# A change to a kernel

A Trainium2 kernel in raw Bass. Each change is traced through the code before it is run; then its result is given, and at the end why.

## The inputs

From the reference program:

~~~python
kernel_name = 'mk_vit_tower_d1_tok_img768_r4_5d4c5c'
~~~

The reference program's inputs, by name, type and shape:

~~~text
x: float32 [16, 3, 112, 112]
L0_tok_conv1_w: float32 [64, 3, 3, 3]
L0_tok_conv1_b: float32 [64]
L0_tok_gn1_g: float32 [64]
L0_tok_gn1_b: float32 [64]
L0_tok_rconv1_w: float32 [64, 64, 3, 3]
L0_tok_rconv1_b: float32 [64]
L0_tok_gn2_g: float32 [64]
L0_tok_gn2_b: float32 [64]
L0_tok_rconv2_w: float32 [64, 64, 3, 3]
L0_tok_rconv2_b: float32 [64]
L0_tok_proj_w: float32 [192, 64, 16, 16]
L0_tok_proj_b: float32 [192]
L0_tok_row_emb: float32 [256, 192]
L0_tok_col_emb: float32 [256, 192]
L0_attn_Wqkv: float32 [192, 576]
L0_attn_bqkv: float32 [576]
L0_attn_Wproj: float32 [192, 192]
L0_attn_bproj: float32 [192]
L0_ffn_gumbel_weights: float32 [3]
L0_ffn_n1l_g: float32 [192]
L0_ffn_n1l_b: float32 [192]
L0_ffn_n1s_g: float32 [192]
L0_ffn_n1s_b: float32 [192]
L0_ffn_w_qkv: float32 [192, 576]
L0_ffn_w_proj: float32 [192, 192]
L0_ffn_b_proj: float32 [192]
L0_ffn_n2l_g: float32 [192]
L0_ffn_n2l_b: float32 [192]
L0_ffn_n2s_g: float32 [192]
L0_ffn_n2s_b: float32 [192]
L0_ffn_w_fc1: float32 [192, 768]
L0_ffn_b_fc1: float32 [768]
L0_ffn_w_fc2: float32 [768, 192]
L0_ffn_b_fc2: float32 [192]
~~~

## The kernel

This version passes the check below. Parts that the changes do not touch are left out, as marked.

~~~python
import concourse.bass as bass
from concourse import mybir
from contextlib import ExitStack
import numpy as np
F32, F16 = mybir.dt.float32, mybir.dt.float16
ALU, ACT = mybir.AluOpType, mybir.ActivationFunctionType
B, C, P, CH, E = 16, 3, 16, 64, 192
HP = 7
ROWS = B * HP
NPAT = ROWS * HP
SL, WD = 9, 18
PAD = SL * WD
HALF = 8 * P
U = 8
Q = 4
UNITS = NPAT // U
GU = 14
GROUPS = UNITS // GU
G = GU * U
FU = E // U
RUN = (U - 1) * PAD + 8 * WD + P
PLANE = (NPAT + 2 * U + 1) * PAD
# ... lines 23 to 25 left out
TR = 55
DENSE = SL * P
NCH = 6
CHN = [22, 22, 21, 21, 21, 21]
CHS = [sum(CHN[:c]) for c in range(NCH)]
WCH = max(CHN)
W1_READY = W_READY = 9
class Chain:
    def __init__(self, eng, sem, base):
        self.eng, self.sem, self.at = eng, sem, base
    def did(self, ins):
        ins.then_inc(self.sem, 1)
# ... lines 38 to 44 stand in the diff
        def sb(name, shape, dt=F32):
            return ctx.enter_context(nc.sbuf_tensor("sb_" + name, shape, dt))
        def sem(name):
            return ctx.enter_context(nc.semaphore(name))
        whi = sb("whi", [128, HALF, E], F16)
        wlo = sb("wlo", [128, 2, WCH, E], F16)
        arena = sb("arena", [128, 2, 2 * G * HALF], F16)
        g2 = arena[:, :, :].rearrange("p b (h g n) -> p b h g n", h=2, g=G)
        f32q = sb("f32q", [128, U * DENSE])
        g1f = f32q[:, 0:U * HALF].rearrange("p (g n) -> p g n", g=U)
        ghl = [sb(f"ghl_{i}", [128, 2, U * PAD], F16) for i in range(2)]
        g2f = sb("g2f", [128, U, HALF])
# ... lines 57 to 67 left out
        gsc = [sb(f"gsc_{s}", [128, w]) for s, w in enumerate(wide)]
        gsh = [sb(f"gsh_{s}", [128, w]) for s, w in enumerate(wide)]
        wid = sb("wid", [128, 2, 3, U])
        eps = sb("eps", [128, 2, U])
# ... lines 72 to 77 stand in the diff
        xhl = b0[0:ROWS, n:n + 12 * 7 * PAD].rearrange("p (q n) -> p q n", q=12)
        n += 12 * 7 * PAD
        fws = b0[:, n:n + 1536].rearrange("p (h t m) -> p h t m", h=2, t=6)
        n += 1536
        tws = b0[:, n:n + 2 * TR].rearrange("p (h m) -> p h m", h=2)
        n += 2 * TR
# ... lines 84 to 86 left out
        wlst = b1[:, 0:HALF * E].rearrange("p (n e) -> p n e", n=HALF)
        stage = [f32q[:, :], b1[:, HALF * E:HALF * E + 2 * U * DENSE].bitcast(F32)]
        wv = wlo[0:TR, :, :, :].rearrange("p a b c -> p (a b c)").bitcast(F32)
        tev = [wv[:, i * U * DENSE:(i + 1) * U * DENSE].rearrange("p (e n) -> p e n", e=U) for i in range(2)]
        wst = whi[:, 0:24, :].rearrange("p a c -> p (a c)").bitcast(F32)
        rst32, fst32 = wst[:, 0:768], wst[:, 768:1536]
        tst32, w1st32 = wst[:, 1536:1536 + TR], wst[0:KC, 1600:1728]
# ... lines 94 to 101 left out
        s_wld, s_xld, s_wprep, s_w1s = sem("weights_loaded"), sem("x_loaded"), sem("weights_prepared"), sem("w1_placed")
        s_cst, s_xvar, s_xstd, s_xz, s_xhl, s_xch = (sem("constants"), sem("x_var"), sem("x_std"), sem("x_zeroed"),
                                               sem("x_split"), sem("x_chain"))
        s_scr, s_zero, s_padz = sem("x_stored"), sem("zero_tile"), sem("pads_zeroed")
        s_wid = sem("parameters_widened")
        s_pld = [sem(f"proj_loaded{i}") for i in range(2)]
        s_psp, s_fold, s_tps = sem("proj_split"), sem("fold_done"), sem("t_done")
        s_whi, s_wlo, s_tev = sem("w_hi"), sem("w_lo_done"), sem("t_evacuated")
        s_ts = [sem(f"t_stored{i}") for i in range(2)]
        s_wst = sem("w_lo_stored")
        s_wch = [sem(f"w_chunk{i}") for i in range(2)]
        s_im = [sem(f"im_loaded{i}") for i in range(2)]
        s_c1, s_rc = sem("conv1_done"), sem("rconv_done")
        s_ms, s_st, s_rd = ([sem(f"{n}{s}") for s in (1, 2)] for n in ("moments", "group_means", "means_read"))
        s_dch, s_pch, s_sh = ([sem(f"{n}{s}") for s in (1, 2)] for n in ("dve_chain", "pool_chain", "affine"))
# ... lines 117 to 122 stand in the diff
            with eng.Fori(0, (GROUPS - 1) // 2) as i:
                group(2 * i + 1, 1, False)
                group(2 * i + 2, 0, False)
        def over_units(eng, g, pair, first):
            pair(g * GU, 0, first)
            with eng.Fori(1, GU // 2) as j:
                pair(g * GU + 2 * j, j, False)
        @block.sync
        def _(sp):
# ... lines 132 to 137 left out
            def load_proj(n, p):
                sp.dma_start(stage[p], a["proj"][:, bass.ds(n * (U * DENSE), U * DENSE)]).then_inc(s_pld[p], 16)
# ... lines 140 to 145 left out
            def fold_io(i, p, last):
                n = 2 * i + p
                if not last:
                    sp.wait_ge(s_psp, 2 * n + 2)
                    load_proj(n + 2, p)
                sp.wait_ge(s_tev, 3 * n + 3)
                sp.dma_start(bass.AP(tensor=ts.tensor, offset=n * (U * TR * DENSE),
                                     ap=[[DENSE, TR], [TR * DENSE, U], [1, DENSE]]),
                             tev[p][:, :, :]).then_inc(s_ts[p], 16)
            with sp.Fori(0, 3) as i:
                for p in range(2):
                    fold_io(i, p, False)
            sp.wait_ge(s_xch, 42)
            for c in range(C):
                sp.dma_start(xs.rearrange("(r w) (c n) -> r c w n", w=7, c=C)[:, c], xt[:, c]).then_inc(s_scr, 16)
            sp.wait_ge(s_xhl, 13)
            for h in range(2):
                sp.dma_start(bass.AP(tensor=scr, offset=h * 6 * PLANE, ap=[[7 * PAD, ROWS], [PLANE, 6], [1, 7 * PAD]]),
                             xhl[:, 6 * h:6 * h + 6, :]).then_inc(s_scr, 16)
            sp.wait_ge(s_zero, 1)
# ... lines 166 to 180 stand in the diff
                                 bass.AP(tensor=scr, offset=u * (U * PAD) + kx,
                                         ap=[[PLANE, 12], [WD, 2], [1, RUN]])).then_inc(s_im[p], 16)
# ... lines 183 to 188 stand in the diff
                             wlod.ap()[:, CHS[c] * E:(CHS[c] + CHN[c]) * E]).then_inc(s_wch[c % 2], 16)
            def group(g, b, first):
                if not first:
                    sp.wait_ge(s_wst, 16)
                for j in range(GU // 2):
                    for p in range(2):
                        u = g * GU + 2 * j + p
                        sp.wait_ge(s_c1, 2 * u + 3)
                        load_im(u + 2, p)
                    if not first and j < NCH:
                        load_chunk(g, j)
# ... lines 200 to 215 stand in the diff
            gp.memset(half_neg[:, :], -0.5).then_inc(s_cst, 1)
            gp.memset(half_pos[:, :], 0.5).then_inc(s_cst, 1)
            gp.memset(eps[:, 0, :], 0.0).then_inc(s_cst, 1)
            gp.memset(eps[:, 1, :], EPS * WS * WS).then_inc(s_cst, 1)
# ... lines 220 to 255 left out
        def _(act):
            def fold_step(i, p, first):
# ... lines 258 to 263 left out
                if not first:
                    act.wait_ge(s_ts[p], 16 * i)
# ... lines 266 to 303 left out
            act.sem_inc(s_g2, 4)
# ... lines 305 to 310 left out
        def _(pe):
# ... lines 312 to 328 left out
            def fold_step(i, p, first):
                n = 2 * i + p
                pe.wait_ge(s_psp, 2 * n + 2)
                for q in range(2):
                    if not first:
                        pe.wait_ge(s_wlo, 2 * (n - 2) + q + 1)
# ... lines 335 to 349 left out
            def conv1(q, p):
                v = im[p][:, :].rearrange("p (g r w) -> p g r w", g=U, r=SL)
                nc.tensor.matmul(c1[q][:, :], w1s[:, :], v[:, q * Q:q * Q + Q, 0:8, 0:P], start=True, stop=True)
                nc.tensor.matmul(c1[q][0:CH, :].rearrange("p (g n) -> p g n", g=Q)[:, :, 0:P], w1s[:, 0:CH],
                                 v[:, q * Q:q * Q + Q, 8, 0:P], start=True, stop=True).then_inc(s_c1, 1)
# ... lines 355 to 367 left out
            def chunk_waits(g, c):
# ... lines 369 to 371 left out
                pe.wait_ge(s_wch[c % 2], 16 * ((NCH // 2) * (g - 1) + c // 2 + 1))
            def emit(u, q, p, g, b, first, im_count, s_idx=None):
# ... lines 374 to 378 left out
                if s_idx is not None and s_idx >= 4:
# ... lines 380 to 382 left out
                    lo, hi = (CHS[c] + (CHN[c] * (part + x)) // 4 for x in range(2))
# ... lines 384 to 387 left out
                if last is not None and part == 3:
                    last.then_inc(s_pj if c == NCH - 1 else s_pc, 1)
                    if c == NCH - 1:
                        pe.sem_inc(s_pc, 1)
# ... lines 392 to 412 left out
            pe.sem_inc(s_c1, 1)
            pe.sem_inc(s_pc, 2)
            pe.sem_inc(s_pj, 1)
            pe.wait_ge(s_w1s, 32)
            pe.wait_ge(s_im[0], 96)
            pe.wait_ge(s_tev, 3 * FU)
            pe.wait_ge(s_wlo, 2 * FU)
# ... lines 420 to 428 left out
            for c in range(NCH):
                chunk_waits(GROUPS, c)
                last = run(project(0, CHS[c], CHS[c] + CHN[c]))
                last.then_inc(s_pj if c == NCH - 1 else s_pc, 1)
        @block.vector
        def _(dve):
# ... lines 435 to 438 left out
            v.tensor_tensor(tst32[:, TR - 1:TR], par[:, 0:1], par[:, 6:7], ALU.add).then_inc(s_wprep, 1)
            dve.wait_ge(s_wprep, 1)
            n = 1
            for src, dst in ((rst32, rws), (fst32, fws), (tst32, tws), (w1st32, w1hl)):
                hi, lo = (dst[:, k].rearrange("p a b -> p (a b)") if len(dst.shape) == 4 else dst[:, k, :] for k in range(2))
                v.tensor_scalar(hi, src, WS, None, ALU.mult).then_inc(s_wprep, 1)
                dve.wait_ge(s_wprep, n + 1)
                v.scalar_tensor_tensor(lo, src, WS, hi, ALU.mult, ALU.subtract).then_inc(s_wprep, 1)
                n += 2
            assert n == W1_READY == W_READY
            def proj_split(i, p, first):
# ... lines 450 to 453 left out
                hi, lo = (ghl[p][:, h, :].rearrange("p (r w) -> p r w", w=WD)[:, :, 1:17] for h in range(2))
                src = stage[p].rearrange("p (r w) -> p r w", w=P)
                v.tensor_scalar(hi, src, WS, None, ALU.mult).then_inc(s_psp, 1)
                dve.wait_ge(s_psp, 2 * n + 1)
                v.scalar_tensor_tensor(lo, src, WS, hi, ALU.mult, ALU.subtract).then_inc(s_psp, 1)
            def w_lo(i, p):
                n = 2 * i + p
                for q in range(2):
                    dve.wait_ge(s_whi, 2 * n + q + 1)
                    sl = bass.ds(n * U + q * Q, Q)
                    v.scalar_tensor_tensor(wlst[:, :, sl].rearrange("p n e -> p e n"),
                                           rc[p][q][:, :].rearrange("p (e n) -> p e n", e=Q), 1.0 / WS,
                                           whi[:, :, sl].rearrange("p n e -> p e n"), ALU.mult,
                                           ALU.subtract).then_inc(s_wlo, 1)
# ... lines 468 to 486 left out
            v.tensor_scalar(xsd[:, 2, :], xsd[:, 1, :], 1e-6, float(P) ** 0.5, ALU.add, ALU.mult).then_inc(s_xvar, 1)
# ... lines 488 to 496 left out
            for q in range(6):
                c, pr = q // 2, q % 2
                src = xt[:, c].rearrange("p w (r k j) -> p w r k j", k=2, j=P)[:, :, :, pr, :]
                dst = [xhl[:, 6 * h + q, :].rearrange("p (w r j) -> p w r j", w=7, r=SL)[:, :, 1:9, 1:17]
                       for h in range(2)]
                v.tensor_copy(dst[0], src).then_inc(s_xhl, 1)
                dve.wait_ge(s_xhl, 2 * q + 2)
                v.tensor_tensor(dst[1], src, dst[0], ALU.subtract).then_inc(s_xhl, 1)
# ... lines 505 to 520 left out
            dve.wait_ge(s_tps, FU)
            dve.wait_ge(s_padz, 3)
            dve.wait_ge(s_scr, 16 * 8)
            v.sem_inc(s_rd[0], 1)
            v.sem_inc(s_rd[1], 1)
            v.sem_inc(s_pjr, 1)
            v.sem_inc(s_sp2, 2)
            def channel_stats(stage_, s, n0, src, at):
                for m in range(Q):
                    v.bn_stats(bn6[s][:, at + m, :], src[:, m * HALF:(m + 1) * HALF]).then_inc(s_dch[stage_], 1)
            def moments(stage_, s, n0):
# ... lines 532 to 538 left out
                v.scalar_tensor_tensor(ms[s][:, 1, :, :], b6[:, :, :, 2], 2.0 / HALF, ms[s][:, 1, :, :], ALU.mult,
                                       ALU.add).then_inc(s_ms[stage_], 1)
            def read_means(stage_, s, n):
                dve.wait_ge(s_st[stage_], n + 1)
                v.tensor_tensor(mst[s][:, :, :], st[:, 0:2 * wide[s]].rearrange("p (a b) -> p a b", a=2),
                                eps[:, :, 0:wide[s]], ALU.add).then_inc(s_rd[stage_], 1)
            def split1(k, q, p):
                dve.wait_ge(s_g1, k + 1)
                src = g1f[:, q * Q:q * Q + Q, :].rearrange("p g (r w) -> p g r w", w=P)
                hi, lo = (ghl[p][:, h, :].rearrange("p (g r w) -> p g r w", g=U, r=SL)[:, q * Q:q * Q + Q, :, 1:17]
# ... lines 549 to 555 left out
                for half, to, at in parts:
                    ins = v.tensor_tensor(lo[half, :, to, :], src[half, :, at, :], hi[half, :, to, :], ALU.subtract)
                ins.then_inc(s_sp1, 1)
            def split2(k, q, buf, slot):
                dve.wait_ge(s_g2, k + 5)
                src = g2f[:, q * Q:q * Q + Q, :]
                hi, lo = (g2[:, buf, h, bass.ds(slot, Q), :] for h in range(2))
                v.tensor_copy(hi, src).then_inc(s_sp2h, 1)
                dve.wait_ge(s_sp2h, k + 1)
                v.tensor_tensor(lo, src, hi, ALU.subtract).then_inc(s_sp2, 1)
            def group(g, b, first):
# ... lines 567 to 588 left out
                def pair(u0, j, first, head):
                    for p in range(2):
                        for q in range(2):
                            if head and p == 1 and q == 1:
                                dve.wait_ge(s_pj, g if not first else 1)
                            slot(u0 + p, q, p, j, head, first)
                pair(g * GU, 0, first, True)
                with dve.Fori(1, GU // 2) as j:
                    pair(g * GU + 2 * j, j, False, False)
            def tokens(g):
                dve.wait_ge(s_pj, g + 2)
                dve.wait_ge(s_emb, 16 * g + 16)
# ... lines 601 to 611 left out
            dve.wait_ge(s_wst, 16)
            with dve.Fori(0, (GROUPS - 1) // 2) as i:
                group(2 * i + 1, 1, False)
                tokens(2 * i)
                group(2 * i + 2, 0, False)
                tokens(2 * i + 1)
            K = 2 * UNITS
            dve.wait_ge(s_rc, K)
            channel_stats(1, N2[1], None, rc[1][1], Q)
            moments(1, N2[1], 10 * (UNITS - 1) + 8)
# ... lines 622 to 627 stand in the diff
NH, HS = 12, 16
HID = 4 * E
HC = E // 2
# ... lines 631 to 637 stand in the diff
        def sem(name):
            return ctx.enter_context(nc.semaphore("t_" + name))
        ident = sb("ident", [128, 128])
        ones = sb("ones", [1, 128])
        khalf = sb("khalf", [128, NT])
# ... lines 643 to 652 stand in the diff
        mrow = sb("mrow", [1, E])
        pjb = sb("pjb", [1, E])
        embt = sb("embt", [128, NT, E])
        xst = sb("xst", [128, NT, C * P * P])
        xsT = [sb(f"xsT{i}", [128, 6, 128]) for i in range(2)]
        h = sb("h", [128, NT, E])
        xn = sb("xn", [128, NT, E])
        x2 = xst[:, :, 0:E]
# ... lines 661 to 664 left out
        xT = sb("xT", [HC, 2, NTOK])
        qkT = big[0:HC, 6144:6144 + 4 * NTOK].rearrange("p (m n) -> p m n", m=4)
        vt = big[:, 10240:10240 + 2 * NT * E].rearrange("p (i j n) -> p i j n", j=HT, n=2 * HS)
        kb = [sb(f"kb{i}", [HC, 2, 2, HT, TI]) for i in range(2)]
# ... lines 669 to 674 left out
        yT = sb("yT", [HC, 2, 128])
        wqkv = [sb(f"wqkv{i}", [HC, 2, 3 * E]) for i in range(2)]
        wpr = [sb(f"wpr{i}", [HC, 2, E]) for i in range(3)]
        qb = sb("qb", [HC, 4])
        vb = sb("vb", [1, E])
        lnp = sb("lnp", [HC, 2, 8])
        w1 = sb("w1", [HC, 2, HID])
        b1 = sb("b1", [128, 6])
        w2 = sb("w2", [128, 6, E])
        w2v = sb("w2v", [128, 3, 6, E])
# ... lines 685 to 700 stand in the diff
        y_p, y_c, yt_p, yt_c, o_p, o_c = (sem("y_psum"), sem("y_done"), sem("yT_psum"), sem("yT_copied"),
                                          sem("o_psum"), sem("o_added"))
        h_p, h_c, m_p, m_c = sem("hid_psum"), sem("hid_gelu"), sem("mlp_psum"), sem("mlp_added")
        block = ctx.enter_context(nc.Block())
# ... lines 705 to 723 stand in the diff
            ld(wpr[1][:, :, :], a["wproj2"].rearrange("(k p) n -> p k n", k=2))
            ld(qb[:, :], a["qkb"])
            ld(vb[:, :], a["vb"])
            ld(lnp[:, :, :], a["lnp"])
            ld(w1[:, :, :], a["w1"].rearrange("(k p) n -> p k n", k=2))
# ... lines 729 to 752 stand in the diff
                nc.gpsimd.tensor_tensor(rs[:, t:t + 1], ve[:, t:t + 1], khalf[:, 0:1], ALU.pow).then_inc(ln_r[n], 1)
            def kblocks(at, t):
                n = at * NT + t
                pool.wait_ge(qk_c, 8 * at + 8)
                if n >= 2:
                    pool.wait_ge(sc_p, n - 1)
                for i in range(2):
                    for k in range(2):
                        src = qkT[:, 2 + k, t * 128 + 64 * i:t * 128 + 64 * i + TI]
                        ins = nc.gpsimd.tensor_tensor(
                            kb[n % 2][:, i, k, :, :], src.unsqueeze(1).broadcast_to((HC, HT, TI)),
                            hmask[:, :].unsqueeze(2).broadcast_to((HC, HT, TI)), ALU.mult)
                ins.then_inc(kb_r, 1)
# ... lines 766 to 776 stand in the diff
                        rstd(2, t - 2)
        @block.scalar
        def _(act):
            act.wait_ge(d_w, 16 * NW)
            def copy(dst, src, done, **kw):
                nc.scalar.activation(dst, src, ACT.Identity if kw else ACT.Copy, **kw).then_inc(done, 1)
            for k in range(3):
                act.wait_ge(wrt_p, k + 1)
                for j in range(2):
                    copy(wrT[:, 2 * k + j, :], bank[k][:, j * E:(j + 1) * E], wrt_c)
            for t in range(NT):
                for k in range(2):
                    act.wait_ge(xt_p, 2 * t + k + 1)
                    n = (4, 2)[k]
# ... lines 791 to 796 stand in the diff
                    for k in range(2):
                        kw = {}
                        if g is not None:
                            c = g + (0 if t < NT // 2 else 2)
                            kw = dict(scale=lnp[:, k, c:c + 1], bias=lnp[:, k, c + 1:c + 2])
                        copy(xT[:, k, t * 128:(t + 1) * 128], bank[t % 4][0:HC, k * 128:(k + 1) * 128], ln_tc, **kw)
            def attention(at):
                for m in range(4):
                    for hf in range(2):
# ... lines 806 to 808 left out
                        copy(qkT[:, m, 512 * hf:512 * hf + 512], bank[4 + n % 4][0:HC, :], qk_c, **kw)
                for i in range(NT):
                    act.wait_ge(v_p, NT * at + i + 1)
                    src = bank[i % 4][:, 0:2 * E].rearrange("p (a j n) -> p a j n", a=2, j=HT)
                    copy(vt[0:64, 2 * i:2 * i + 2, :, 0:HS], src[0:64, :, :, 0:HS], v_c)
                    for k in range(2):
                        copy(vt[64:128, 2 * i + k, :, HS:2 * HS], src[64:128, 1 - k, :, HS:2 * HS], v_c)
                def exp(t):
                    n = at * NT + t
                    act.wait_ge(sc_r, n + 1)
                    nc.scalar.activation(pr[n % 2][:, :, 0:TI], pr[n % 2][:, :, 0:TI], ACT.Exp).then_inc(ex, 1)
                exp(0)
                exp(1)
                for t in range(NT + 1):
                    n = at * NT + t
                    if t < NT:
                        for k in range(2):
                            act.wait_ge(pt_p, 2 * n + k + 1)
                            m = (4, 2)[k]
                            copy(pT[:, 4 * k:4 * k + m, :], bank[4 + k][:, 0:m * 128].rearrange("p (a b) -> p a b", a=m), pt_c)
                    if t >= 1:
                        act.wait_ge(yt_p, n)
                        copy(yT[:, :, :], bank[7][0:HC, 0:256].rearrange("p (a b) -> p a b", a=2), yt_c)
                    if t + 2 < NT:
                        exp(t + 2)
            act.wait_ge(vz, 1)
# ... lines 835 to 840 left out
            for v in range(4):
                for j in range(6):
# ... lines 843 to 845 left out
                    nc.scalar.activation(hid[v % 2][:, j, :], bank[n % 4][:, :], ACT.Gelu, bias=b1[:, j:j + 1],
                                         scale=1.0).then_inc(h_c, 1)
                    n += 1
        @block.tensor
# ... lines 850 to 856 stand in the diff
                        last = nc.tensor.transpose(bank[k][:, j * E + e * HC:j * E + (e + 1) * HC],
# ... lines 858 to 868 stand in the diff
                    for j in range((4, 2)[k]):
                        m = 4 * k + j
# ... lines 871 to 877 stand in the diff
                    xt(t + 1)
                pe.wait_ge(xt_c, 2 * t + 2)
                if t >= 4:
                    pe.wait_ge(tk_c, t - 3)
                o = bank[4 + t % 4][:, 0:E]
                mm(o, ones[:, :], brow[:, 0, :], start=True, stop=False)
                for m in range(6):
                    last = mm(o, xsT[t % 2][:, m, :], wrT[:, m, :], start=False, stop=(m == 5))
                last.then_inc(tk_p, 1)
            def transposed(n, m):
                for t in range(NT):
# ... lines 889 to 891 left out
                    for k in range(2):
                        last = nc.tensor.transpose(bank[t % 4][0:HC, k * 128:(k + 1) * 128],
                                                   xn[:, t, k * HC:(k + 1) * HC], ident[:, :])
                    last.then_inc(ln_tp, 1)
            def attention(at, n_tc):
# ... lines 897 to 939 left out
                for t in range(NT + 1):
                    n = at * NT + t
                    if t < NT:
                        pe.wait_ge(ex, n + 1)
                        for j in range(HT):
                            last = nc.tensor.transpose(bank[4 + j // 4][:, (j % 4) * 128:(j % 4 + 1) * 128],
                                                       pr[n % 2][:, 2 * j:2 * j + 2, :].rearrange("p a b -> p (a b)"),
                                                       ident[:, :])
                            if j in (3, 5):
                                last.then_inc(pt_p, 1)
                    if t >= 1:
# ... lines 951 to 953 left out
                        for k in range(2):
                            last = nc.tensor.transpose(bank[7][0:HC, k * 128:(k + 1) * 128], y[:, k * HC:(k + 1) * HC],
                                                       ident[:, :])
# ... lines 957 to 959 left out
                    if t < NT:
                        for j in range(HT):
                            if j % 4 == 0:
                                pe.wait_ge(pt_c, 2 * n + j // 4 + 1)
                            for i in range(2):
                                last = mm(bank[6][64 * i:64 * i + 64, j * 2 * HS:(j + 1) * 2 * HS],
                                          pT[:, j, 64 * i:64 * i + 64], vt[:, 2 * t + i, j, :], start=True, stop=True)
                        last.then_inc(y_p, 1)
                    if t >= 1:
                        pe.wait_ge(yt_c, n)
                        small = at == 1 and t - 1 >= NT // 2
                        wp = wpr[at + small]
                        o = bank[7][:, 256:256 + E]
                        mm(o, ones[:, :], brow[:, 1 + at + small, :], start=True, stop=False)
# ... lines 974 to 982 stand in the diff
            keep = (E, E, E // 2, E // 3)
            def hidden(v):
                for j in range(6):
# ... lines 986 to 988 left out
                    ks = [(k, min(HC, keep[v] - HC * k)) for k in range(2) if keep[v] > HC * k]
                    for x, (k, c) in enumerate(ks):
                        last = mm(bank[n % 4][:, :], w1[0:c, k, j * 128:(j + 1) * 128],
                                  xT[0:c, k, 512 * (v > 0):512 * (v > 0) + 512], start=(x == 0), stop=(x == len(ks) - 1))
                    last.then_inc(h_p, 1)
            def second(v):
                pe.wait_ge(h_c, 6 * v + 6)
                w = keep[v]
                for t in range(4):
                    o = bank[4 + t]
                    if v == 1:
                        pe.wait_ge(m_c, t + 1)
                    if v <= 1:
                        mm(o[:, 0:E], ones[:, :], brow2[:, v, :], start=True, stop=False, skip_group_check=True)
# ... lines 1003 to 1013 left out
        def _(dve):
            v = nc.vector
            count = [0]
            def link(ins):
                count[0] += 1
                ins.then_inc(dch, 1)
                dve.wait_ge(dch, count[0])
            def variance(n, t, x):
                link(v.bn_stats(st6[:, t, :], x[:, t, :]))
                link(v.bn_aggr(mv[:, t, :], st6[:, t, :]))
                v.tensor_scalar(ve[:, t:t + 1], mv[:, t, 1:2], EPS, None, ALU.add).then_inc(ln_v[n], 1)
            def normed(n, t, x, dst):
# ... lines 1026 to 1047 stand in the diff
            for i, c in enumerate((E, E // 2, E // 3)):
                link(v.tensor_scalar(mrow[:, 0:c], mrow[:, 0:c], gw[0:1, i:i + 1], None, ALU.add))
            link(v.tensor_tensor(brow[:, 3, :], brow[:, 2, :], mrow[:, :], ALU.mult))
            link(v.tensor_tensor(brow2[:, 1, :], brow2[:, 0, :], mrow[:, :], ALU.mult))
            link(v.tensor_scalar(wpr[2][:, :, :], wpr[1][:, :, :], gw[0:HC, 0:1], None, ALU.mult))
# ... lines 1053 to 1073 stand in the diff
                    dve.wait_ge(sc_p, n + 1)
                    if n >= 2:
                        dve.wait_ge(pt_p, 2 * (n - 1))
                    p, m = pr[n % 2], mx[n % 2]
                    src = [bank[2 * (n % 2) + k][:, 0:HT * TI].rearrange("p (a b) -> p a b", a=HT) for k in range(2)]
                    heads = [slice(HT * k, HT * k + HT) for k in range(2)]
                    if at == 0:
                        for k in range(2):
                            ins = v.tensor_tensor(p[:, heads[k], 0:TI], src[k],
                                                  causal[:, :].unsqueeze(1).broadcast_to((128, HT, TI)), ALU.add)
                        link(ins)
                        src = [p[:, heads[k], 0:TI] for k in range(2)]
                    for k in range(2):
                        ins = v.tensor_reduce(m[:, heads[k]], src[k], AX.X, ALU.max)
                    link(ins)
                    for k in range(2):
                        ins = v.tensor_tensor(p[:, heads[k], 0:TI], src[k],
                                              m[:, heads[k]].unsqueeze(2).broadcast_to((128, HT, TI)), ALU.subtract)
# ... lines 1092 to 1094 left out
                for t in range(NT + 1):
                    n = at * NT + t
                    if t < NT:
                        dve.wait_ge(ex, n + 1)
                        link(v.tensor_reduce(sm[n % 2][:, :], pr[n % 2][:, :, 0:TI], AX.X, ALU.add))
# ... lines 1100 to 1103 left out
                    if t < NT:
                        dve.wait_ge(y_p, n + 1)
                        dve.wait_ge(dch, count[0])
                        v.tensor_tensor(y[:, :].rearrange("p (a b) -> p a b", a=NH),
                                        bank[6][:, 0:E].rearrange("p (a b) -> p a b", a=NH),
                                        ri[n % 2][:, :].unsqueeze(2).broadcast_to((128, NH, HS)), ALU.mult).then_inc(y_c, 1)
                    if t >= 1:
                        dve.wait_ge(o_p, n)
                        v.tensor_tensor(x[:, t - 1, :], x[:, t - 1, :], bank[7][:, 256:256 + E], ALU.add).then_inc(o_c, 1)
                        dve.wait_ge(o_c, n)
                        norms(at, t - 1)
            def norms(at, t):
                if at == 0:
                    if t < NT:
                        variance(1, t, h)
                    if 1 <= t <= NT:
                        normed(1, t - 1, h, x2)
                        dve.wait_ge(ln_x[1], t)
                        variance(2, t - 1, x2)
                    if t >= 2:
                        normed(2, t - 2, x2, xn)
                else:
                    if t < NT:
                        variance(3, t, x2)
                    if 1 <= t <= NT:
                        normed(3, t - 1, x2, xn)
                        ins = v.tensor_tensor(h[:, t - 1, :], h[:, t - 1, :], x2[:, t - 1, :], ALU.add)
                        if t == NT:
                            link(ins)
# ... lines 1133 to 1137 left out
            for half in range(2):
                for t in range(4):
                    dve.wait_ge(m_p, t + 1 if half == 0 else 12 + t + 1)
                    n = 4 * half + t
                    v.tensor_tensor(h[:, n, :], h[:, n, :], bank[4 + t][:, 0:E], ALU.add).then_inc(m_c, 1)
def build_program(nc, a, out):
# ... lines 1144 to 1151 stand in the diff
    o["x"] = inp["x"].reshape(B, C, HP, P, HP, P).transpose(1, 0, 2, 4, 3, 5).reshape(C, ROWS, HP, P * P)
    names = ("conv1_b", "gn1_g", "gn1_b", "rconv1_b", "gn2_g", "gn2_b", "rconv2_b")
    o["params"] = np.stack([np.concatenate([tokp[n], tokp[n]]) for n in names], 1)
    r1 = tokp["rconv1_w"].transpose(1, 2, 3, 0)
    r2 = tokp["rconv2_w"].transpose(0, 2, 3, 1)
    rb, fb = np.zeros((2, CH, 2, 3, 2, CH), r1.dtype), np.zeros((2, CH, 2, 3, 2, CH), r1.dtype)
    for slot, hin, hout, ky in ((0, 0, 1, 0), (0, 1, 0, 0), (0, 1, 1, 1), (1, 0, 0, 1), (1, 0, 1, 2), (1, 1, 0, 2)):
        rb[hin, :, slot, :, hout] = r1[:, ky]
        fb[hin, :, slot, :, hout] = r2[:, 2 - ky, ::-1]
    o["rbands"], o["fbands"] = rb.reshape(128, 768), fb.reshape(128, 768)
    w1 = tokp["conv1_w"]
    tb = np.zeros((2, CH, TR), w1.dtype)
    for half in range(2):
        tb[half, :, 27 * half:27 * half + 27] = w1.reshape(CH, 27)
    o["tband"] = tb.reshape(128, TR)
    wb = np.zeros((KC, 2, CH), w1.dtype)
    for kx in range(3):
        for c in range(C):
            for dy in range(4):
                par, up = dy % 2, dy // 2
                rows = [kx * 24 + (6 * k + 2 * c + par) * 2 + up for k in range(2)] + [KA + kx * 12 + (2 * c + par) * 2 + up]
                for half in range(2):
                    if 0 <= dy - half <= 2:
                        wb[rows, half] = w1[:, c, dy - half, kx]
# ... lines 1176 to 1188 left out
    at = []
# ... lines 1190 to 1193 left out
    pos = np.zeros((2, 64, 2, E), tokp["row_emb"].dtype)
# ... lines 1195 to 1227 left out
~~~

## The check

Each version is built for the chip and then run in the instruction-level simulator with its race detector on. The run must end, and the outputs must be finite and agree with the reference within bounds. A version can fail by a data race, a semaphore race, a deadlock, NaN or inf, wrong values, a read of memory that it has not written, or a refusal by the build. The simulator fills memory that was never written with NaN and refuses most reads of bytes that still belong to an earlier tile. The race detector takes semaphore waits and drains, with what follows from them, as order. Queue order serves between TensorE's matmuls and transposes, except in the row-tile case below; on another engine it does not order a compute instruction's write after an earlier compute instruction's read, whatever the distance. It also counts as data races, when nothing orders them, two engines on one PSUM bank and 32-partition quadrant, reads included; two matmuls from different row tiles of one tiling mode into one bank and quadrant; and two Pool instructions in which different Q7 cores both read or both write the same 16 partitions, the cores being counted from each operand's start partition. A wait on an engine's compute instruction covers its earlier compute instructions. Most reads of SBUF or PSUM bytes last written under another tensor's name are refused, padding included.

## Change 1, to the kernel above

~~~diff
--- before.py
+++ after.py
@@ -38,7 +38,7 @@
         self.at = self.at + 1
     def wait(self):
         self.eng.wait_ge(self.sem, self.at)
-def build_front(nc, a, emb, xs, ts):
+def build_front(nc, a, emb, xs, ts, wrd):
     scr = nc.dram_tensor("x_planes", (12, PLANE), F16)
     wlod = nc.dram_tensor("w_lo", (128, HALF * E), F16)
     with ExitStack() as ctx:
@@ -72,6 +72,13 @@
         half_neg = sb("half_neg", [128, U])
         half_pos = sb("half_pos", [128, 21])
         tok = sb("tok", [G, E])
+        COL = TR // C * DENSE
+        b1f = arena[0:E // 2, 1, :].bitcast(F32)
+        tc_ = [b1f[:, i * 2 * COL:(i + 1) * 2 * COL].rearrange("p (e t n) -> p e t n", e=2, n=DENSE) for i in range(2)]
+        n = 4 * COL
+        wr = b1f[:, n:n + 2 * (C * P * P + 1)].rearrange("p (e n) -> p e n", e=2)
+        n += 2 * (C * P * P + 1)
+        tbias = b1f[:, n:n + 2 * DENSE].rearrange("p (e n) -> p e n", e=2)
         b0, b1 = arena[:, 0, :], arena[:, 1, :]
         n = 2 * C * 7 * 256
         xt = b0[0:ROWS, 0:n].bitcast(F32).rearrange("p (c w n) -> p c w n", c=C, w=7)
@@ -117,6 +124,8 @@
         s_g1, s_sp1h, s_sp1 = sem("gelu1_done"), sem("split1_hi"), sem("split1_done")
         s_g2, s_sp2h, s_sp2 = sem("gelu2_done"), sem("split2_hi"), sem("split2_done")
         s_pc, s_pj, s_pjr, s_emb = sem("chunk_used"), sem("projected"), sem("tokens_out"), sem("emb_stored")
+        s_tc, s_tb = [sem(f"fold_colour{i}") for i in range(2)], sem("fold_bias")
+        s_tcd, s_wz, s_wr = sem("colour_summed"), sem("wr_sums"), sem("wr_stored")
         block = ctx.enter_context(nc.Block())
         def over_groups(eng, group):
             group(0, 0, True)
@@ -166,15 +175,6 @@
             for n, k in ((NPAT, U), (NPAT + U, U), (NPAT + 2 * U, 1)):
                 sp.dma_start(bass.AP(tensor=scr, offset=n * PAD, ap=[[PLANE, 12], [1, k * PAD]]),
                              zt[:, 0:k * PAD]).then_inc(s_scr, 16)
-            with sp.Fori(3, FU // 2 - 1) as i:
-                for p in range(2):
-                    fold_io(i, p, False)
-            for p in range(2):
-                fold_io(FU // 2 - 1, p, True)
-            sp.wait_ge(s_wlo, 2 * FU)
-            sp.dma_start(wlod.ap(), b1[:, 0:HALF * E]).then_inc(s_wst, 16)
-            sp.wait_ge(s_scr, 16 * 8)
-            sp.sem_inc(s_emb, 16)
             def load_im(u, p):
                 for kx in range(3):
                     sp.dma_start(im[p][24 * kx:24 * kx + 24, 0:RUN],
@@ -183,6 +183,17 @@
                     sp.dma_start(im[p][KA + 12 * kx:KA + 12 * kx + 12, 0:RUN],
                                  bass.AP(tensor=scr, offset=u * (U * PAD) + kx,
                                          ap=[[PLANE, 6], [WD, 2], [1, RUN]])).then_inc(s_im[p], 16)
+            with sp.Fori(3, FU // 2 - 1) as i:
+                for p in range(2):
+                    fold_io(i, p, False)
+            sp.wait_ge(s_scr, 16 * 8)
+            load_im(0, 0)
+            load_im(1, 1)
+            for p in range(2):
+                fold_io(FU // 2 - 1, p, True)
+            sp.wait_ge(s_wlo, 2 * FU)
+            sp.dma_start(wlod.ap(), b1[:, 0:HALF * E]).then_inc(s_wst, 16)
+            sp.sem_inc(s_emb, 16)
             def load_chunk(g, c):
                 sp.wait_ge(s_pc, (g - 1) * NCH + c + 1)
                 sp.dma_start(wlo[:, c % 2, 0:CHN[c], :].rearrange("p n e -> p (n e)"),
@@ -200,16 +211,32 @@
                 if not first:
                     sp.wait_ge(s_pjr, g + 1)
                     sp.dma_start(emb[bass.ds((g - 1) * G, G), :], tok[:, :]).then_inc(s_emb, 16)
-            load_im(0, 0)
-            load_im(1, 1)
             over_groups(sp, group)
-            for c in range(NCH):
+            def load_colour(c):
+                for e in range(2):
+                    for half in range(2):
+                        n = 27 * half + 9 * c
+                        sp.dma_start(tc_[c % 2][:, e, 9 * half:9 * half + 9, :].rearrange("p t n -> p (t n)"),
+                                     ts[e * (E // 2):(e + 1) * (E // 2), n:n + 9, :].rearrange("e t n -> e (t n)")
+                                     ).then_inc(s_tc[c % 2], 16)
+            sp.wait_ge(s_ts[0], 16 * (FU // 2))
+            sp.wait_ge(s_ts[1], 16 * (FU // 2))
+            load_chunk(GROUPS, 0)
+            load_chunk(GROUPS, 1)
+            for e in range(2):
+                sp.dma_start(tbias[:, e, :], ts[e * (E // 2):(e + 1) * (E // 2), TR - 1, :]).then_inc(s_tb, 16)
+            load_colour(0)
+            load_colour(1)
+            for c in range(2, NCH):
                 load_chunk(GROUPS, c)
+            sp.wait_ge(s_tcd, 1)
+            load_colour(2)
+            sp.wait_ge(s_tcd, C)
+            sp.dma_start(wrd.rearrange("(e p) n -> p e n", e=2), wr).then_inc(s_wr, 16)
             sp.wait_ge(s_pjr, GROUPS + 1)
             sp.dma_start(emb[(GROUPS - 1) * G:NPAT, :], tok[:, :]).then_inc(s_emb, 16)
             sp.wait_ge(s_emb, 16 * GROUPS + 16)
-            sp.wait_ge(s_ts[0], 16 * (FU // 2))
-            sp.wait_ge(s_ts[1], 16 * (FU // 2))
+            sp.wait_ge(s_wr, 16)
         @block.gpsimd
         def _(pool):
             gp = nc.gpsimd
@@ -622,6 +649,30 @@
             read_means(1, N2[1], UNITS - 1)
             for k in (K - 3, K - 2, K - 1):
                 split2(k, k % 2, 0, (2 * GU + k - K) * Q)
+            dve.wait_ge(s_pj, GROUPS)
+            v.memset(wr, 0.0).then_inc(s_wz, 1)
+            n = 1
+            for c in range(C):
+                dve.wait_ge(s_tc[c % 2], 16 * 4 * (c // 2 + 1))
+                for ky in range(3):
+                    for kx in range(3):
+                        for py in range(2):
+                            d = py - ky + 1
+                            half, off = (0, (d + 1) // 2) if d % 2 else (1, d // 2)
+                            lo, hi = max(0, kx - 1), min(P, P + kx - 1)
+                            for e in range(2):
+                                T = tc_[c % 2][:, e].rearrange("p t (s x) -> p t s x", x=P)
+                                o = wr[:, e, c * P * P:(c + 1) * P * P].rearrange("p (r k x) -> p r k x", k=2, x=P)
+                                o = o[:, :, py, lo:hi]
+                                dve.wait_ge(s_wz, max(1, n - 1))
+                                v.tensor_tensor(o, o, T[:, 9 * half + 3 * ky + kx, off:off + 8, lo - kx + 1:hi - kx + 1],
+                                                ALU.add).then_inc(s_wz, 1)
+                                n += 1
+                if c == 0:
+                    dve.wait_ge(s_tb, 32)
+                    v.tensor_reduce(wr[:, :, C * P * P:], tbias[:, :, :].unsqueeze(2), mybir.AxisListType.X, ALU.add)
+                dve.wait_ge(s_wz, n)
+                v.sem_inc(s_tcd, 1)
             tokens(GROUPS - 1)
 NT = 8
 TI = HP * HP
@@ -631,7 +682,7 @@
 HT = NH // 2
 NTOK = NT * 128
 LOWEST = float(np.finfo(np.float32).min)
-def build_tail(nc, a, emb, xs, ts, out):
+def build_tail(nc, a, emb, xs, wrd, out):
     with ExitStack() as ctx:
         def sb(name, shape, dt=F32):
             return ctx.enter_context(nc.sbuf_tensor("tl_" + name, shape, dt))
@@ -643,10 +694,8 @@
         hmask = sb("hmask", [HC, HT])
         causal = sb("causal", [128, TI])
         pos = sb("pos", [128, 2, E])
-        big = sb("big", [128, 2 * TR * 144])
-        tl = big[0:HC, :].rearrange("p (e t n) -> p e t n", e=2, t=TR)
-        wr = sb("wr", [HC, 2, C * P * P])
-        wrb = sb("wrb", [HC, 2])
+        big = sb("big", [128, 10240 + 2 * NT * E])
+        wr = sb("wr", [HC, 2, C * P * P + 1])
         wrT = sb("wrT", [128, 6, E])
         brow = sb("brow", [1, 5, E])
         brow2 = sb("brow2", [1, 2, E])
@@ -685,16 +734,17 @@
         gw = sb("gw", [128, 3])
         hid = [big[:, i * 3072:(i + 1) * 3072].rearrange("p (j n) -> p j n", j=6) for i in range(2)]
         bank = [ctx.enter_context(nc.psum_tensor(f"bank{i}", [128, 512], F32)) for i in range(8)]
-        d_w, d_tl, d_x, d_out = sem("weights"), sem("tl"), sem("tokens"), sem("out")
+        d_w, d_wb, d_tl, d_out = sem("weights"), sem("weights_of_branches"), sem("residual_weights"), sem("out")
+        d_x = [sem(f"tokens{k}") for k in range(NT // 2)]
         zer = sem("zeroed")
         dch, pch = sem("dve_chain"), sem("pool_chain")
         wprep = sem("wprep")
-        wrs, wrt_p, wrt_c = sem("wr_sum"), sem("wrT_psum"), sem("wrT_copied")
+        wrt_p, wrt_c = sem("wrT_psum"), sem("wrT_copied")
         AX = mybir.AxisListType
         xt_p, xt_c, tk_p, tk_c = sem("xT_psum"), sem("xT_copied"), sem("tok_psum"), sem("tok_done")
         ln_v, ln_r, ln_x = ([sem(f"{n}{k}") for k in range(4)] for n in ("ln_var", "ln_rstd", "ln_x"))
         ln_tp, ln_tc = sem("ln_t_psum"), sem("ln_t_copied")
-        vz = sem("values_zeroed")
+        vz, prp = sem("values_zeroed"), sem("gated_weights")
         qk_p, qk_c, v_p, v_c = sem("qk_psum"), sem("qk_copied"), sem("v_psum"), sem("v_copied")
         kb_r, sc_p, sc_r, ex, pt_p, pt_c = (sem("kblocks"), sem("scores"), sem("scores_shifted"), sem("exp"),
                                            sem("pT_psum"), sem("pT_copied"))
@@ -705,19 +755,28 @@
         @block.sync
         def _(sp):
             def ld(dst, src):
-                sp.dma_start(dst, src).then_inc(d_w, 16)
-            for e in range(2):
-                sp.dma_start(tl[:, e], ts[e * HC:(e + 1) * HC]).then_inc(d_tl, 16)
-            sp.wait_ge(zer, 6)
-            for i in range(2):
-                sl = slice(64 * i, 64 * i + TI)
-                sp.dma_start(xst[sl, :, :], xs.rearrange("(t i n) e -> i n t e", i=2, n=TI)[i]).then_inc(d_x, 16)
-                sp.dma_start(embt[sl, :, :], emb.rearrange("(t i n) e -> i n t e", i=2, n=TI)[i]).then_inc(d_x, 16)
+                sp.dma_start(dst, src).then_inc(done, 16)
+            done = d_w
+            sp.dma_start(wr[:, :, :], wrd.rearrange("(e p) n -> p e n", e=2)).then_inc(d_tl, 16)
             ld(ident[:, :], a["ident"])
+            ld(pos[:, :, :], a["pos"])
+            ld(pjb[:, :], a["proj_b"])
+            ld(brow[:, 1:3, :], a["brow"])
+            ld(brow2[:, 0, :], a["b2"])
+            for k in range(NT // 2):
+                for i in range(2):
+                    for dst, src in ((xst, xs), (embt, emb)):
+                        width = src.shape[1]
+                        n = 2 - (k == NT // 2 - 1 and i == 1)
+                        sp.dma_start(dst[64 * i:64 * i + 64, 2 * k:2 * k + n, :],
+                                     bass.AP(tensor=src.tensor, offset=(4 * k + i) * TI * width,
+                                             ap=[[width, 64], [2 * TI * width, n], [1, width]])).then_inc(d_x[k], 16)
+            for dst, src in ((xst, xs), (embt, emb)):
+                sp.dma_start(dst[64:64 + TI, NT - 1, :], src[NPAT - TI:NPAT, :]).then_inc(d_x[NT // 2 - 1], 16)
+                sp.dma_start(dst[64 + TI:128, NT - 1, :], src[0:64 - TI, :]).then_inc(d_x[NT // 2 - 1], 16)
+            done = d_wb
             ld(hmask[:, :], a["hmask"])
             ld(causal[:, :], a["causal"])
-            ld(pos[:, :, :], a["pos"])
-            ld(pjb[:, :], a["proj_b"])
             ld(wqkv[0][:, :, :], a["wqkv1"].rearrange("(k p) n -> p k n", k=2))
             ld(wqkv[1][:, :, :], a["wqkv2"].rearrange("(k p) n -> p k n", k=2))
             ld(wpr[0][:, :, :], a["wproj1"].rearrange("(k p) n -> p k n", k=2))
@@ -729,24 +788,19 @@
             ld(b1[:, :], a["b1"])
             ld(w2[:, :, :], a["w2"].rearrange("(k p) n -> p k n", p=128))
             ld(gw[:, :], a["gw"])
-            ld(brow[:, 1:3, :], a["brow"])
-            ld(brow2[:, 0, :], a["b2"])
             for t in range(NT):
                 sp.wait_ge(m_c, t + 1)
                 for i in range(2):
                     sp.dma_start(out[2 * t + i], h[64 * i:64 * i + TI, t, :]).then_inc(d_out, 16)
             sp.wait_ge(d_out, 16 * 2 * NT)
-        NW = 18
+        NW, NWB = 5, 13
         @block.gpsimd
         def _(pool):
-            nc.gpsimd.memset(xst[:, :, :], 0.0).then_inc(zer, 1)
-            nc.gpsimd.memset(embt[:, :, :], 0.0).then_inc(zer, 1)
             nc.gpsimd.memset(khalf[:, :], -0.5).then_inc(zer, 1)
             nc.gpsimd.memset(ones[:, :], 1.0).then_inc(zer, 1)
             for i in range(2):
                 nc.gpsimd.memset(pr[i][:, :, :], 0.0).then_inc(zer, 1)
-            pool.wait_ge(zer, 6)
-            pool.wait_ge(wrs, 1)
+            pool.wait_ge(zer, 4)
             nc.gpsimd.memset(vt[:, :, :, :], 0.0).then_inc(vz, 1)
             def rstd(n, t):
                 pool.wait_ge(ln_v[n], t + 1)
@@ -766,11 +820,11 @@
             for t in range(NT):
                 rstd(0, t)
             for at in range(2):
-                kblocks(at, 0)
-                kblocks(at, 1)
+                for t in range(3):
+                    kblocks(at, t)
                 for t in range(NT + 2):
-                    if t + 2 < NT:
-                        kblocks(at, t + 2)
+                    if t + 3 < NT:
+                        kblocks(at, t + 3)
                     if 1 <= t <= NT:
                         rstd(1 if at == 0 else 3, t - 1)
                     if at == 0 and t >= 2:
@@ -791,6 +845,7 @@
                     if t >= 2 and k == 0:
                         act.wait_ge(tk_p, t - 1)
                     copy(xsT[t % 2][:, 4 * k:4 * k + n, :], bank[2 * (t % 2) + k][:, 0:n * 128].rearrange("p (a b) -> p a b", b=128), xt_c)
+            act.wait_ge(d_wb, 16 * NWB)
             def transposed(n, g=None):
                 for t in range(NT):
                     act.wait_ge(ln_tp, n * NT + t + 1)
@@ -850,7 +905,7 @@
         def _(pe):
             mm = nc.tensor.matmul
             pe.wait_ge(d_w, 16 * NW)
-            pe.wait_ge(wrs, 1)
+            pe.wait_ge(d_tl, 16)
             for k in range(3):
                 for j in range(2):
                     for e in range(2):
@@ -858,11 +913,13 @@
                                                    wr[:, e, (2 * k + j) * 128:(2 * k + j + 1) * 128], ident[0:HC, 0:HC])
                 last.then_inc(wrt_p, 1)
             for e in range(2):
-                last = nc.tensor.transpose(bank[3][0:1, e * HC:(e + 1) * HC], wrb[:, e:e + 1], ident[0:HC, 0:HC])
+                last = nc.tensor.transpose(bank[3][0:1, e * HC:(e + 1) * HC], wr[:, e, C * P * P:], ident[0:HC, 0:HC])
             last.then_inc(wrt_p, 1)
             pe.wait_ge(wrt_c, 6)
             pe.wait_ge(wprep, 1)
             def xt(t):
+                if t % 2 == 0:
+                    pe.wait_ge(d_x[t // 2], 64 + 64 * (t == NT - 2))
                 for k in range(2):
                     if t >= 2:
                         pe.wait_ge(xt_c, 2 * (t - 2) + k + 1)
@@ -871,7 +928,6 @@
                         last = nc.tensor.transpose(bank[2 * (t % 2) + k][:, j * 128:(j + 1) * 128],
                                                    xst[:, t, m * 128:(m + 1) * 128], ident[:, :])
                     last.then_inc(xt_p, 1)
-            pe.wait_ge(d_x, 64)
             xt(0)
             for t in range(NT):
                 if t + 1 < NT:
@@ -974,9 +1030,11 @@
                         for k in range(2):
                             last = mm(o, yT[:, k, :], wp[:, k, :], start=False, stop=(k == 1))
                         last.then_inc(o_p, 1)
+            pe.wait_ge(d_wb, 16 * NWB)
             transposed(0, 0)
             attention(0, 2 * NT)
             transposed(1, 2)
+            pe.wait_ge(prp, 1)
             attention(1, 4 * NT)
             transposed(2, 3)
             pe.wait_ge(ln_tc, 6 * NT)
@@ -1026,22 +1084,26 @@
                 dve.wait_ge(ln_r[n], t + 1)
                 v.tensor_scalar(dst[:, t, :], x[:, t, :], mv[:, t, 0:1], rs[:, t:t + 1], ALU.subtract,
                                 ALU.mult).then_inc(ln_x[n], 1)
-            link(v.memset(wr[:, :, :], 0.0))
-            dve.wait_ge(d_tl, 32)
-            for e in range(2):
-                T = tl[:, e].rearrange("p t (s x) -> p t s x", x=P)
-                W = wr[:, e, :].rearrange("p (c r k x) -> p c r k x", c=C, k=2, x=P)
-                for ky in range(3):
-                    for kx in range(3):
-                        for py in range(2):
-                            d = py - ky + 1
-                            half, off = (0, (d + 1) // 2) if d % 2 else (1, d // 2)
-                            lo, hi = max(0, kx - 1), min(P, P + kx - 1)
-                            row = 27 * half + 3 * ky + kx
-                            o = W[:, :, :, py, lo:hi]
-                            link(v.tensor_tensor(o, o, T[:, row:row + 19:9, off:off + 8, lo - kx + 1:hi - kx + 1], ALU.add))
-            v.tensor_reduce(wrb[:, :], tl[:, :, TR - 1, :], AX.X, ALU.add).then_inc(wrs, 1)
             dve.wait_ge(d_w, 16 * NW)
+            dve.wait_ge(wrt_p, 4)
+            v.tensor_tensor(brow[:, 0, :], bank[3][0:1, 0:E], pjb[:, :], ALU.add).then_inc(wprep, 1)
+            def token(t):
+                dve.wait_ge(tk_p, t + 1)
+                v.tensor_tensor(h[:, t, :], bank[4 + t % 4][:, 0:E], embt[:, t, :], ALU.add).then_inc(tk_c, 1)
+                dve.wait_ge(tk_c, t + 1)
+                variance(0, t, h)
+                if t >= 1:
+                    normed(0, t - 1, h, xn)
+            dve.wait_ge(zer, 4)
+            for k in range(NT // 2):
+                dve.wait_ge(d_x[k], 64 + 64 * (k == NT // 2 - 1))
+                tiles = embt[:, 2 * k:2 * k + 2, :]
+                for m in range(2):
+                    link(v.tensor_tensor(tiles, tiles, pos[:, m, :].unsqueeze(1).broadcast_to((128, 2, E)), ALU.add))
+                for t in (2 * k, 2 * k + 1):
+                    token(t)
+            normed(0, NT - 1, h, xn)
+            dve.wait_ge(d_wb, 16 * NWB)
             for i in range(3):
                 v.tensor_scalar(w2v[:, i, :, :], w2[:, :, :], gw[:, i:i + 1], None, ALU.mult)
             link(v.memset(mrow[:, :], 0.0))
@@ -1053,21 +1115,7 @@
             for i, c in ((1, HC), (2, E // 3)):
                 link(v.scalar_tensor_tensor(wpr[2][0:c, 0, 0:c], wpr[1][0:c, 0, 0:c], gw[0:c, i:i + 1],
                                             wpr[2][0:c, 0, 0:c], ALU.mult, ALU.add))
-            dve.wait_ge(wrt_p, 4)
-            v.tensor_tensor(brow[:, 0, :], bank[3][0:1, 0:E], pjb[:, :], ALU.add).then_inc(wprep, 1)
-            dve.wait_ge(d_x, 64)
-            dve.wait_ge(zer, 6)
-            for k in range(2):
-                link(v.tensor_tensor(embt[:, :, :], embt[:, :, :], pos[:, k, :].unsqueeze(1).broadcast_to((128, NT, E)),
-                                     ALU.add))
-            for t in range(NT):
-                dve.wait_ge(tk_p, t + 1)
-                v.tensor_tensor(h[:, t, :], bank[4 + t % 4][:, 0:E], embt[:, t, :], ALU.add).then_inc(tk_c, 1)
-                dve.wait_ge(tk_c, t + 1)
-                variance(0, t, h)
-                if t >= 1:
-                    normed(0, t - 1, h, xn)
-            normed(0, NT - 1, h, xn)
+            v.sem_inc(prp, 1)
             def attention(at, x):
                 def soft(t):
                     n = at * NT + t
@@ -1144,8 +1192,9 @@
     emb = nc.dram_tensor("scratch_emb", (NPAT, E), F32).ap()
     xs = nc.dram_tensor("scratch_x", (NPAT, C * P * P), F32).ap()
     ts = nc.dram_tensor("scratch_fold", (E, TR, SL * P), F32).ap()
-    build_front(nc, a, emb, xs, ts)
-    build_tail(nc, a, emb, xs, ts, out)
+    wrd = nc.dram_tensor("scratch_residual", (E, C * P * P + 1), F32).ap()
+    build_front(nc, a, emb, xs, ts, wrd)
+    build_tail(nc, a, emb, xs, wrd, out)
 def layout(inp):
     o = {}
     tokp = {k[7:]: v for k, v in inp.items() if k.startswith("L0_tok_")}
~~~

### Trace

1. The diff, in order.
- `build_front` gains `wrd`. `tc_`, `wr` and `tbias` become float32 views of `arena[0:96, 1, :]`.
- New semaphores are `s_tc[2]`, `s_tb`, `s_tcd`, `s_wz`, `s_wr`.
- `load_im(0, 0)` and `load_im(1, 1)` move ahead of the last two `fold_io`. The `s_scr` wait moves with them.
- After `over_groups`, SP loads the fold colours and stores `wrd`. DVE forms the residual weights before `tokens(GROUPS - 1)`.
- Tail: `big` shrinks, `wr` is loaded whole, and `wrb`, `wrs` go. `d_w` splits into `d_w`/`d_wb`, and `d_x` becomes four semaphores.
- SP loses `sp.wait_ge(zer, 6)`. Pool loses the memsets of `xst` and `embt`, so `zer` ends at 4. `kblocks` runs three ahead.
- PE waits `d_tl`, `d_x[t // 2]`, `d_wb`, `prp`. DVE does the tokens before the gated weights.

2. Arena views. A half holds 2·112·128 = 28672 fp16, or 14336 float32. COL = 18·144 = 2592, so the two `tc_` end at 10368, `wr` at 11906 and `tbias` at 12194. All of it fits, under the one tensor name `sb_arena`.

3. Is arena half 1 still being read when SP fills it? GROUPS is 7, and group 5 sits in half 1 and is projected during group 6. SP's group 6 ends with `sp.wait_ge(s_pjr, g + 1)`, that is 7. The initial `v.sem_inc(s_pjr, 1)` plus six `tokens` make 7, and `tokens(5)` waits `s_pj` at 7, after that projection. DVE's `memset(wr)` waits `s_pj` at GROUPS, also 7. Half 1 is free on both queues.

4. Colour sums. The memset brings `s_wz` to 1, and op number n brings it to n+1. Op n waits `max(1, n - 1)`. Op 3 waits 2, which is op 1 done, and op 1 is the last one on the same `e`. Op 2 touches only e=1, and its wait at 1 covers the memset. After colour 0, n is 37 (36 ops), and `dve.wait_ge(s_wz, n)` precedes `sem_inc(s_tcd, 1)`, so `load_colour(2)` overwrites `tc_[0]` only after its readers. The bias `tensor_reduce` carries no increment, but the increments of colour 1 come behind it on DVE and `sp.wait_ge(s_tcd, C)` follows those. Its operands are [96,2,1,144] to [96,2,1], which agree.

5. Counts. `s_tc[0]` gets 4 DMAs, 64, then 128 for colour 2; DVE waits 64 and 128. `s_tb` gets 32. `s_ts` gets 12 stores of 16 each, matching `16 * (FU // 2)`. `load_chunk(7, 1)` waits `s_pc` at 38 = 2 + 36, reached at the end of group 6. Chunks 2 to 5 wait only on PE chunks, while DVE's colours 0 and 1 are already requested, so no cycle appears.

6. The moved `load_im` reads `scr`, whose eight stores are waited by `sp.wait_ge(s_scr, 16 * 8)` just above. The declaration of `im` is left out; nothing printed makes it alias the fold's buffers.

7. Tail loads. `d_w` has ident, pos, pjb, brow, brow2: 5, equal to NW. `d_wb` has 13, equal to NWB. For k=0, two halves by two tensors give 64. For k=3 the four extra DMAs give 128, which PE (t=6) and DVE both wait. The last strided read starts at row 686 and ends at 750; tile 7's second half takes rows 735 to 784, then rows 0 to 15. All 128 partitions of each tile are written, so the lost zero fill leaves no unwritten row. `vt` ends at 10240 + 3072 = 13312, the size of `big`.

8. Removed waits. The old `sp.wait_ge(zer, 6)` stood before the x loads, so a wait on `d_x` also carried the Pool memsets, `ones` among them. PE had `pe.wait_ge(d_x, 64)` before its first token. Who orders `ones` for PE now?
- The writer is `nc.gpsimd.memset(ones[:, :], 1.0).then_inc(zer, 1)` on Pool.
- The first reader is `mm(o, ones[:, :], brow[:, 0, :], start=True, stop=False)` on PE at t=0.

9. PE's waits before that read are `d_w` 80, `d_tl` 16, `wrt_c` 6, `wprep` 1, `d_x[0]` 64 and `xt_c` 2; `tk_c` is waited only from t=4.
- `d_w`, `d_tl` and `d_x[0]` come from SP DMAs, and SP now waits on nothing of Pool before issuing them.
- `wrt_c` and `xt_c` come from ACT, which so far has waited only `d_w`, `wrt_p` and `xt_p`.
- `wprep` comes from DVE after `d_w` and `wrt_p`. DVE's `dve.wait_ge(zer, 4)` stands after that increment, so it is not carried.

No chain reaches Pool.

10. Could timing or a hidden line close it? The memset will probably finish long before the DMAs land, so values are likely right. But the Trainium skill's overview says the engines run in parallel and synchronise only through semaphores, and that unsynced access to the same memory is a hazard. The PE prologue up to this matmul is visible in the printed lines and hunks, with no `zer` wait. Both accesses are inside the same block, so its entry does not separate them. It is a read after an unordered write on `tl_ones`.

11. The other users of the memsets. `khalf` is read on Pool after `pool.wait_ge(zer, 4)`. `pr` is written by DVE after its `zer` wait. `vt` no longer overlaps `tl`, and ACT waits `vz`.

12. Remaining places. Gated weights: `wpr[2]` is read by PE in `attention(1)` after `prp`, which DVE raises behind the last `link`. `kblocks` at n=2 waits `sc_p` at 1, which PE reaches from tile 0's blocks alone. `hmask` reaches Pool through `qk_c`, raised by ACT after `d_wb`. bank 3 is read by DVE before `wprep`, and PE's `xt(1)` comes after it.

13. Weighing. The front's new sums close, the counts agree and no deadlock shows. One fault stands, and it holds on every schedule as a missing order: the deleted SP wait on `zer` was the only path from Pool's memset of `ones` to PE's first token matmul. The forecast is a data race on `ones`.

Verdict before the run: it fails with a data race (chance of passing: 6 in 100).

### Result

The version failed with a data race.

~~~text
RaceCondition: Single-core race (core 0)
READ(tl_ones) without proper synchronization with prior op WRITE(tl_ones) which is Pool instruction #2086, but this READ is only synchronized with Pool instructions through #2084.
Prior Instruction I-8800 :  PL Memset out=[dt.float32@tl_ones_set:[[128, 1], [1, 128]]] mode=Const constant=1065353216  update:S[t_zeroed]++1
Current Instruction I-9405 :  PE Matmult wait:S[t_xT_copied]>=2 out=[dt.float32@bank4_set:[[512, 128], [1, 192]]] in=[dt.float32@tl_brow_set:[[960, 1], [1, 192]], dt.float32@tl_ones_set:[[128, 1], [1, 128]]] start_tensor_calc=True stop_tensor_calc=False tile_size=(32, 128) tile_position=(0, 0) 
~~~

## Trying a fix

Steps 8 to 10 found this fault. The write is the Pool memset of `tl_ones`, #2086; the read is the PE matmul I-9405 into `bank4`, waiting `xT_copied` at 2 and covered only through Pool #2084. PE must wait `zer` at 4 itself before its first token matmul.

~~~diff
--- before.py
+++ after.py
@@ -918,4 +918,5 @@
             pe.wait_ge(wrt_c, 6)
             pe.wait_ge(wprep, 1)
+            pe.wait_ge(zer, 4)
             def xt(t):
                 if t % 2 == 0:
~~~

Four Pool memsets raise `zer` to 4 before Pool waits on anything else in the tail, so the new wait is satisfiable and closes no cycle. It precedes every PE read of `ones`, also those in later stages. `pr` and `vt` keep their own paths through `zer` on DVE and `vz` on ACT. The remaining risk is a fault hidden behind this one, likely in the attention pipeline with `kblocks` three ahead or in left-out lines. Chance of passing: 82 in 100.

The patched version passed the check.

The pass confirms that the wait closes the reported race and that no other fault shows in the simulator; the patched version was not run on a chip. The patch cures the fault. The cause says "PE must wait `zer` at 4 itself", but DVE's `dve.wait_ge(zer, 4)` moved ahead of the `wprep` increment would serve too. At 4, PE also waits for the two `pr` memsets, which `ones` does not need. No part of the change is given up.

## Why change 1 failed

The rule is in the Trainium skill's architecture page: engines run in parallel, meet only through semaphores, and unsynced access to the same memory is a real hazard. Before the change, SP's `sp.wait_ge(zer, 6)` ahead of the token loads and PE's `pe.wait_ge(d_x, 64)` formed the chain from Pool to PE. On a chip the memset likely lands long before the loads, but nothing guarantees it; a late one would give a wrong bias row (not run).

The trace in hindsight. Steps 8 to 10 decided it: they traced the removed SP wait to its second role and followed each PE wait to its source. Recounted: 5 `d_w` loads, 13 `d_wb` loads, `d_x[3]` at 128, `zer` at 4, `s_wz` at 37 after 36 sums, `s_pc` at 38, arena end 12194 of 14336. Step 6 has a slip: of the eight stores that raise `s_scr`, three go to `xs` and only five to `scr`; the wait covers all eight, so its conclusion stands. Step 6 rested on the left-out declaration of `im`, step 3 on the left-out increment of `s_pjr` in `tokens`, and step 12 on the left-out PE lines of `attention` that raise `sc_p`. The patched version keeps the new colour sums, strided loads and deeper `kblocks` and adds one wait, so the check found no fault in those; that settles nothing about the chip.

To carry over. When a change removes a wait along with the writes it seemed to serve, list every write that raised its semaphore and check that each other reader, on other engines too, still has a chain of waits to that write.
